# A change to a kernel

A Trainium2 kernel in raw Bass. Each change is traced through the code before it is run; then its result is given, and at the end why.

## The inputs

From the reference program:

~~~python
kernel_name = 'mk_conv_seq_d1_conv_nchw512_e7a863'
_drawn_inputs = setup_inputs
def setup_inputs(seed: int = 0):
    np.random.seed(seed)
    _w = jnp.asarray
    def _rec_inputs():
        import jax
        import jax.numpy as jnp
        _gk = jax.random.key(seed)
        x = -0.0001732 + 1 * jax.random.normal(jax.random.fold_in(_gk, 1), (4, 512, 48, 48), jnp.float32)
        return x
    x = _rec_inputs()
    def _L0_conv_setup():
        import jax, jax.numpy as jnp
        import numpy as np
        import math
        C = 512
        N_HEADS = 8
        N_GROUPS = 32
        EPS = 1e-05
        key = jax.random.key(seed)
        k1, k2, k3 = jax.random.split(key, 3)
        B, H, W = (4, 48, 48)
        x = jax.random.normal(k1, (B, C, H, W), dtype=jnp.float32)
        gn_w = jnp.ones((C,), jnp.float32)
        gn_b = jnp.zeros((C,), jnp.float32)
        qkv_w = jax.random.normal(k2, (3 * C, C), jnp.float32) * (1.0 / math.sqrt(C))
        qkv_b = jnp.zeros((3 * C,), jnp.float32)
        proj_w = jax.random.normal(k3, (C, C), jnp.float32) * (1.0 / math.sqrt(C))
        proj_b = jnp.zeros((C,), jnp.float32)
        return {'x': x, 'gn_w': gn_w, 'gn_b': gn_b, 'qkv_w': qkv_w, 'qkv_b': qkv_b, 'proj_w': proj_w, 'proj_b': proj_b}
    _L0_conv_all = _L0_conv_setup()
    _L0_conv_in = {k: v for k, v in _L0_conv_all.items() if k in ('gn_w', 'gn_b', 'qkv_w', 'qkv_b', 'proj_w', 'proj_b', )}
    del _L0_conv_all
    return {
        "x": x,
        "L0_conv_gn_w": _L0_conv_in["gn_w"],
        "L0_conv_gn_b": _L0_conv_in["gn_b"],
        "L0_conv_qkv_w": _L0_conv_in["qkv_w"],
        "L0_conv_qkv_b": _L0_conv_in["qkv_b"],
        "L0_conv_proj_w": _L0_conv_in["proj_w"],
        "L0_conv_proj_b": _L0_conv_in["proj_b"],
    }
def setup_inputs(seed=0):
    import zlib
    import numpy as np
    out = dict(_drawn_inputs(seed))
    spreads = {'L0_conv_gn_w': (1.0, 0.2),
     'L0_conv_gn_b': (0.0, 0.1),
     'L0_conv_qkv_b': (0.0, 0.1),
     'L0_conv_proj_b': (0.0, 0.1)}
    factors = {}
    for name, (base, spread) in spreads.items():
        noise = np.random.default_rng([zlib.crc32(name.encode()), seed]).standard_normal(out[name].shape)
        drawn = base * np.exp(spread * noise) if base else spread * noise
        out[name] = jnp.asarray(drawn.astype(out[name].dtype))
    for name, factor in factors.items():
        out[name] = (out[name] * factor).astype(out[name].dtype)
    return out
~~~

## The kernel

This version passes the check below. Parts that the changes do not touch are left out, as marked.

~~~python
import concourse.bass as bass
from concourse import mybir
from contextlib import ExitStack
def attention_block_program(nc, x, gn_w, gn_b, wqkv_t, bqk, bv, wproj_t, bproj, att, out):
    fp32 = mybir.dt.float32
    fp32r = mybir.dt.float32r
    ALU = mybir.AluOpType
    ACT = mybir.ActivationFunctionType
    AX = mybir.AxisListType
    B, C, T = x.shape
    H = 8
    D = C // H
    CT = C // 128
# ... lines 14 to 16 left out
    PAIRS = H // 2
    N = 384
    CH = T // N
    QT = N // 128
    KT = T // 128
# ... lines 22 to 28 left out
    VG = KT // 3
# ... lines 30 to 32 left out
    XPARTS = 3
    XW = T // XPARTS
    XITEMS = CT * XPARTS
    PIECES = 4
    FIN_AFTER = 2
    AHEAD = KT + 6
    UNIT_KEYS = (256, 512)
    EARLY_Q = 2
    PROBS_PRIMED = AHEAD + 1
    INNER, LAST = range(2)
    PARTS = 4
    SPREAD = (((0, 0, 2), (1, 2, 4)), ((3, 0, 1), (4, 1, 2), (5, 2, 4)), ((6, 0, 1), (7, 1, 2), (8, 2, 4)))
    LAST_OWN_Q = (((0, 0, 2), (1, 2, 4)), ((3, 0, 2), (4, 2, 4)), ((5, 0, 2), (6, 2, 4)), ((7, 0, 2), (8, 2, 4)))
    FINAL_OWN_Q = (((0, 0, 2), (1, 2, 4)), ((4, 0, 1), (6, 1, 2), (8, 2, 3), (10, 3, 4)),
                   ((12, 0, 1), (14, 1, 2), (16, 2, 3), (18, 3, 4)), ((21, 0, 1), (23, 1, 2), (25, 2, 3), (27, 3, 4)))
    LAST_RUNS = ((13, (1, 1, 2)), (16, (1, 1, 1, 1)),
                 *((r + d, n) for r in (21, 30, 39) for d, n in ((0, (1, 1, 2)), (3, (1, 1, 2)), (6, (2, 2)))),
                 *((r, (2, 2)) for r in (48, 50, 52)))
# ... lines 51 to 56 stand in the diff
    def kind_of(p):
        return LAST if p == PAIRS - 1 else INNER
    def batch_plan(more_batches):
        before, after = ([[] for _ in range(PAIRS * SLOTS)] for _ in range(2))
        def whole(at, s, key):
            at[s].append((key, 0, PARTS))
        for p in range(PAIRS):
            s0, kind = p * SLOTS, kind_of(p)
            own_q = [("q", p, c) for c in range(EARLY_Q, CH)]
            next_k = [("k", p + 1, c) for c in range(CH)]
            next_q = [("q", p + 1, c) for c in range(EARLY_Q)]
            next_v = [("v", p + 1, g) for g in range(VG)]
            if kind == INNER:
                for n, key in enumerate(own_q + next_k + next_q + next_v):
                    for s, a, b in SPREAD[n % 3]:
                        before[s0 + n // 3 * BLOCK_SLOTS + s].append((key, a, b))
            else:
                for key, parts in zip(own_q, LAST_OWN_Q if more_batches else FINAL_OWN_Q):
                    for s, a, b in parts:
                        before[s0 + s].append((key, a, b))
                if more_batches:
                    for key, (s, parts) in zip(next_k + next_q + next_v, LAST_RUNS):
                        done = 0
                        for n in parts:
                            before[s0 + s].append((key, done, done + n))
                            s, done = s + 1, done + n
            if p == PAIRS - 2 and more_batches:
                whole(before, s0 + MEAN_SLOT, ("groupmean", PAIRS, 0))
                whole(before, s0 + VAR_SLOT, ("groupvar", PAIRS, 0))
# ... lines 86 to 89 left out
    def completed(items):
        return [key for key, _, b in items if b == PARTS]
    PLANS = [batch_plan(True), batch_plan(False)]
    TAIL = ("finish", PAIRS - 1, CH - 1)
    def stream_uses(plan):
        before, after = plan
        keys = [k for i in range(PAIRS * SLOTS) for k in completed(before[i] + after[i])] + [TAIL]
        return {k: n for n, k in enumerate(keys)}
    USES = [stream_uses(plan) for plan in PLANS]
    def prep_numbers(keys):
        return {k: n for n, k in enumerate(k for k in keys if k[0] in "qk")}
# ... lines 101 to 117 stand in the diff
    FIRST_UNITS = [k for k in FIRST if k[0] == "aux"]
    def first_count(bank):
        return sum(1 for k, _ in FIRST_USES.values() if k == bank)
    def use(b, last, key):
        return 0, first_count(0) + len(USES[0]) * b + USES[last][key]
    def prep_number(b, last, key):
        return len(FIRST_PREPS) + len(PREPS[0]) * b + PREPS[last][key]
    def unit_at(s, last):
        u = s + AHEAD
# ... lines 127 to 129 left out
    neg_rows = nc.dram_tensor("neg_rows", (2 * QT, 128), fp32, kind="Internal").ap()
    def ends_block(unit):
        _, qt, kc = unit
        return kc == CH - 1 and qt % QT == QT - 1
    def block_of(unit):
        p, qt, _ = unit
        return p * CH + qt // QT
    with ExitStack() as ctx:
        def sb(name, shape, dt=fp32):
            return ctx.enter_context(nc.sbuf_tensor(name, shape, dt))
        def sem(name):
            return ctx.enter_context(nc.semaphore(name))
        q_hi = sb("q_hi", [128, T], fp32r)
        q_lo = sb("q_lo", [128, T], fp32r)
        k_hi = [sb(f"k_hi{i}", [128, T], fp32r) for i in range(2)]
        k_lo = [sb(f"k_lo{i}", [128, T], fp32r) for i in range(2)]
        seeds = [sb(f"seeds{i}", [128, 2 * N]) for i in range(2)]
        xn = sb("xn", [128, CT, T])
        xtile = sb("xtile", [128, XPARTS, XW])
# ... lines 149 to 156 left out
        wq = sb("wq", [128, CT, 128])
        wk = sb("wk", [128, CT, 128])
        wv = sb("wv", [128, CT, 128])
        wproj_hi = sb("wproj_hi", [128, CT, C], fp32r)
        wproj_lo = sb("wproj_lo", [128, CT, C], fp32r)
# ... lines 162 to 164 left out
        groups = sb("groups", [128, 128])
        ones = sb("ones", [128, D])
# ... lines 167 to 169 left out
        bias_q = sb("bias_q", [128, H])
        bias_k = sb("bias_k", [128, H])
        spare = sb("spare", [128, 1])
        warm = sb("warm", [128, 1])
# ... lines 174 to 178 left out
        gw, gb, pb, bvs = cols(0), cols(1), cols(2), cols(3)
        next_a, next_b, res_a, res_b = cols(4), cols(5), cols(6), cols(7)
# ... lines 181 to 183 left out
        def unit_keys(kc):
            start = kc // 2 * sum(UNIT_KEYS) + kc % 2 * UNIT_KEYS[0]
            return slice(start, start + UNIT_KEYS[kc % 2])
        def head(e):
            return slice(e * D, (e + 1) * D)
        def pair_bias(bias, p):
            return bias[:, p % PAIRS * 2:p % PAIRS * 2 + 1]
# ... lines 191 to 198 left out
        att_raw = [four(xtile[:, :, :].rearrange("p a b -> p (a b)")), att_raw1[:, :, :]]
        att_hi = [att_hi0[:, :, :], four(k_hi[last_keys])]
        att_lo = [att_lo0[:, :, :], four(k_lo[last_keys])]
        wproj_full = xtile[:, :, :].rearrange("p a b -> p (a b)")[:, 0:CT * C].rearrange("p (k n) -> p k n", n=C)
        scores = ctx.enter_context(nc.psum_tensor("scores", [128, 2, 2, 512], fp32))
        oacc = ctx.enter_context(nc.psum_tensor("oacc", [128, 512], fp32))
        aux_banks = ctx.enter_context(nc.psum_tensor("aux_banks", [128, 2, 512], fp32))
        pool_bank = ctx.enter_context(nc.psum_tensor("pool_bank", [128, 512], fp32))
        def bank(u):
            k = u[0]
            return pool_bank[:, :] if k == 0 else scores[:, (k - 1) // 2, (k - 1) % 2, :]
        consts_in = sem("consts_in")
        wproj_in = sem("wproj_in")
        wproj_hi_ready = sem("wproj_hi_ready")
        wproj_lo_ready = sem("wproj_lo_ready")
        wq_in = sem("wq_in")
        wk_in = sem("wk_in")
        wv_in = sem("wv_in")
        x_in = [sem(f"x_in{i}") for i in range(XPARTS)]
        x0_in = [sem(f"x0_in{i}") for i in range(CT)]
        consts_made = sem("consts_made")
        masks_filled = sem("masks_filled")
        stats_taken = sem("stats_taken")
        stats_done = sem("stats_done")
        dev_ready = sem("dev_ready")
        root_ready = sem("root_ready")
        coefs_ready = sem("coefs_ready")
        shift_ready = sem("shift_ready")
# ... lines 227 to 232 stand in the diff
        aux_full = sem("aux_full")
        aux_done = sem("aux_done")
        negated = sem("negated")
        neg_ready = sem("neg_ready")
        neg_out = sem("neg_out")
# ... lines 238 to 250 left out
        att_hi_ready = sem("att_hi_ready")
        att_lo_ready = sem("att_lo_ready")
# ... lines 253 to 256 left out
        stored = [sem(f"stored{i}") for i in range(2)]
        block = ctx.enter_context(nc.Block())
        def first_batch(k):
            return k == 0
        def wait_full(engine, u):
            engine.wait_ge(bank_full[u[0]], u[1] + 1)
        def wait_free(engine, u):
            engine.wait_ge(bank_free[u[0]], u[1] + 1)
        def units_done(b, s):
            return AHEAD + BSTEPS * b + s + 1
        def fin_steps(j):
            t = GS * (BLOCK_SLOTS * (j + 1) + FIN_AFTER) + GS
            return [t, t + 1, t + 2, t + 4]
        def pieces_at():
            at = {}
            for p in range(PAIRS):
                for j in range(CH):
                    if (p, j) != (PAIRS - 1, CH - 1):
                        for i, t in enumerate(fin_steps(j)):
                            at.setdefault(p * STEPS + t, []).append((p * CH + j, i))
# ... lines 277 to 284 left out
        STATS_STEPS = {STATS_S0 + STATS_AT + STATS_EVERY * n: n for n in range(XITEMS)}
        NORM_STEPS = {LAST_S0 + NORM_AT + NORM_EVERY * n: n for n in range(XITEMS)}
        @block.sync
        def _(sp):
# ... lines 289 to 292 left out
            def load_x(b, m):
                if m < XITEMS:
                    i, part = m // XPARTS, m % XPARTS
                else:
                    part, i = (m - XITEMS) // CT, (m - XITEMS) % CT
                buf = m % XPARTS
                sp.dma_start(xtile[:, buf, :], x[bass.ds(b, 1), i * 128:(i + 1) * 128, part * XW:(part + 1) * XW]
                             .rearrange("b c t -> (b c) t")).then_inc(x_in[buf], 16)
            def send_max(n, blk):
                par = blk % 2
                sp.wait_ge(neg_ready, n + 1)
                for i in range(4):
                    sp.dma_start(neg_rows[:, 32 * i:32 * (i + 1)],
                                 neg_cols[32 * i:32 * i + 2 * QT, :]).then_inc(neg_out, 16)
                sp.wait_ge(neg_out, 64 * (n + 1))
                if n >= 2:
                    sp.wait_ge(seeded, PRIMED + KT * (n - 1))
                sp.dma_start(seeds[par][:, :], neg_rows.rearrange("r q -> (r q)").partition_broadcast(128))\
                  .then_inc(seeds_in[par], 16)
# ... lines 312 to 315 left out
            def stream(b, last):
                before, _ = PLANS[last]
                nb = b + 1
                for s in range(BSTEPS):
                    p, t = s // STEPS, s % STEPS
                    kind = kind_of(p)
                    if s == STATS_S0 and not last:
                        sp.wait_ge(xn_ready, XITEMS * (b + 1))
                        for m in range(XPARTS):
                            load_x(nb, m)
                    if s in STATS_STEPS and not last:
                        n = STATS_STEPS[s]
                        sp.wait_ge(stats_taken, XITEMS * (b + 1) + n + 1)
                        load_x(nb, n + XPARTS)
                    if s in NORM_STEPS and not last and NORM_STEPS[s] + XPARTS < XITEMS:
                        n = NORM_STEPS[s]
                        sp.wait_ge(xn_ready, XITEMS * (b + 1) + n + 1)
                        load_x(nb, XITEMS + n + XPARTS)
                    unit = unit_at(s, last)
                    if unit is not None and ends_block(unit):
                        blk = block_of(unit)
                        send_max(BLOCKS * b + blk, blk)
                    if s in PUT_AT:
                        blk = PUT_AT[s]
                        put_block(b, blk)
                        if blk == BLOCKS - 4:
                            sp.wait_ge(xn_ready, XITEMS * (b + 1 if last else b + 2))
                            sp.wait_ge(att_out, PRIMED + 16 * (BLOCKS * b + blk + 1))
                            load_att(b, 0)
                            load_att(b, 1)
                        elif blk == BLOCKS - 2:
                            sp.wait_ge(att_out, PRIMED + 16 * (BLOCKS * b + blk + 1))
                            load_next_att(b, 0)
                    if s % GS < GS - 1:
                        continue
                    for key in completed(before[s // GS]):
                        if key == ("q", p, CH - 1) and not (last and p == PAIRS - 1):
                            wait_full(sp, use(b, last, key))
                            load_weights(wq, (p + 1) % PAIRS, 0, wq_in)
                        elif key == ("k", p + 1, CH - 1) and not (last and p >= PAIRS - 2):
                            wait_full(sp, use(b, last, key))
                            load_weights(wk, (p + 2) % PAIRS, D, wk_in)
                        elif key == ("v", p + 1, VG - 1) and not (last and p >= PAIRS - 2):
                            wait_full(sp, use(b, last, key))
                            load_weights(wv, (p + 2) % PAIRS, 2 * D, wv_in)
            def load_att(b, tc):
                i = tc % 2
                sp.dma_start(att_raw[i], att[:, :, chunk(tc)].rearrange("k c t -> c k t")).then_inc(att_back[i], 16)
            def load_next_att(b, tc):
                sp.wait_ge(att_lo_ready, CT * (CH * b + tc + 1))
# ... lines 366 to 386 left out
            for s in (att_out, stored[0], stored[1]):
                sp.sem_inc(s, PRIMED)
            for i in range(CT):
                sp.dma_start(xn[:, i, :], x[0, i * 128:(i + 1) * 128, :]).then_inc(x0_in[i], 16)
            load_weights(wk, 0, D, wk_in)
            load_weights(wq, 0, 0, wq_in)
            for dst, src in ((gw, gn_w), (gb, gn_b), (pb, bproj), (bvs, bv)):
                sp.dma_start(dst, src).then_inc(consts_in, 16)
            for dst, r in ((bias_q, 0), (bias_k, D)):
                for e in range(2):
                    sp.dma_start(dst[head(e), 0:H - e], bqk[r:r + D, e:H]).then_inc(consts_in, 16)
            load_weights(wv, 0, 2 * D, wv_in)
# ... lines 399 to 407 stand in the diff
                projection(b)
            for b in range(B):
                batch(b, b == B - 1)
            for i in range(2):
# ... lines 412 to 415 left out
            for signal in (wq_in, wk_in, wv_in):
                sp.wait_ge(signal, 32 * PAIRS * B)
        @block.tensor
        def _(pe):
            mm = nc.tensor.matmul
            def bank_for(u):
                if u[1] > 0:
                    pe.wait_ge(bank_free[u[0]], u[1])
                return bank(u)
            def filled(ins, u):
                ins.then_inc(bank_full[u[0]], 1)
            def prep(w, c, u, since=0, until=PARTS):
                to = bank(u) if since else bank_for(u)
                for k in range(CT * since // PARTS, CT * until // PARTS):
                    for e in range(2):
                        last = mm(to[head(e), 0:N], w[:, k, head(e)], xn[:, k, chunk(c)],
                                  start=(k == 0), stop=(k == CT - 1))
                if until == PARTS:
                    filled(last, u)
            def v_group(vg, u, since=0, until=PARTS):
                to = bank(u) if since else bank_for(u)
                for n in range(3 * CT * since // PARTS, 3 * CT * until // PARTS):
                    i, k = n // CT, n % CT
                    for half in range(2):
                        t0 = (3 * vg + i) * 128 + half * D
                        last = mm(to[head(half), i * 128:(i + 1) * 128], xn[:, k, t0:t0 + D],
                                  wv[:, k, :], start=(k == 0), stop=(k == CT - 1))
                if until == PARTS:
                    filled(last, u)
            def max_unit(n, p, qt, kc):
                if n > 0:
                    pe.wait_ge(aux_done, n)
                for e in range(2):
                    last = mm(aux_banks[:, e, 0:UNIT_KEYS[kc % 2]], q_hi[head(e), qt * 128:(qt + 1) * 128],
# ... lines 450 to 457 left out
            def finish(b, blk, u):
                pe.wait_ge(added, PRIMED + ADDS * (BLOCKS * b + blk + 1))
                to = bank_for(u)
# ... lines 461 to 464 left out
            def make_scores(s, b):
# ... lines 466 to 470 left out
                for n, (ks, qs) in enumerate(((k_hi[par], q_hi), (k_lo[par], q_hi), (k_hi[par], q_lo))):
                    for e in range(2):
                        last = mm(slot[:, e, :], ks[head(e), keys], qs[head(e), queries],
                                  start=False, stop=(n == 2), skip_group_check=True)
                last.then_inc(scores_full, 1)
            def open_banks():
                for slot in range(2):
                    for e in range(2):
                        last = mm(scores[:, slot, e, 0:N], k_hi[0][head(e), 0:128], q_hi[head(e), chunk(0)],
                                  start=True, stop=True)
                last.then_inc(banks_opened, 1)
            def make_pv(s, b, last):
                p, t = s // STEPS, s % STEPS
                kt = t % KT
                if t == 0 and p > 0:
                    wait_free(pe, use(b, last, ("v", p, VG - 1)))
# ... lines 487 to 489 left out
                for e in range(2):
                    ins = mm(oacc[head(e), 0:N], vals[p % 2][:, kt, head(e)],
                             prob(s)[:, e * N:(e + 1) * N], start=(kt == 0), stop=(kt == KT - 1))
                ins.then_inc(pv_done, 1)
            def unit_of_step(s, b, last):
# ... lines 495 to 497 left out
                p, qt, kc = unit
                if kc == 0 and qt % QT == 0:
                    if qt == 0:
                        wait_free(pe, use(b, last, ("k", p, CH - 1)))
                    wait_free(pe, use(b, last, ("q", p, qt // QT)))
                max_unit(AHEAD + BSTEPS * b + s, p, qt, kc)
            def behind(key, since, until, b, last):
# ... lines 505 to 507 left out
                if kind == "q":
                    if since == 0:
                        pe.wait_ge(wq_in, 32 * (pairs + 1))
                    prep(wq, i, u, since, until)
                elif kind == "k":
                    if since == 0:
                        pe.wait_ge(wk_in, 32 * (pairs + 1))
                    if p == PAIRS and i % 2 == 0:
                        pe.wait_ge(xn_ready, XITEMS * (b + 1) + CT * (i // 2 + 1))
                    prep(wk, i, u, since, until)
                elif kind == "v":
                    if since == 0:
                        pe.wait_ge(wv_in, 32 * (pairs + 1))
                    v_group(i, u, since, until)
                elif kind == "finish":
                    finish(b, p * CH + i, u)
                elif kind == "groupmean":
# ... lines 525 to 527 left out
            def stream(b, last):
                before, after = PLANS[last]
                for i in range(PAIRS * SLOTS):
# ... lines 531 to 535 left out
                    for key, since, until in before[i]:
                        behind(key, since, until, b, last)
# ... lines 538 to 540 left out
                    for key, since, until in after[i]:
                        behind(key, since, until, b, last)
                make_pv(BSTEPS - 2, b, last)
                make_pv(BSTEPS - 1, b, last)
            def projection(b, last):
                pe.wait_ge(wproj_lo_ready, 1)
                for tc in range(CH):
                    i = tc % 2
                    if tc == 2:
                        finish(b, BLOCKS - 1, use(b, last, TAIL))
                        if not last:
                            wait_free(pe, use(b, last, ("v", PAIRS, VG - 1)))
                    for low in range(2):
                        pe.wait_ge(att_lo_ready if low else att_hi_ready, CT * (CH * b + tc + 1))
                        products = ([(wproj_hi, att_lo[i])] if low
                                    else [(wproj_hi, att_hi[i]), (wproj_lo, att_hi[i])])
                        for ot in range(CT):
                            n = tc * CT + ot
                            if not low and n >= 4:
                                pe.wait_ge(proj_saved, PRIMED + PJ * b + n - 3)
                            for w, a in products:
                                for k in range(CT):
                                    ins = mm(scores[:, n // 2 % 2, n % 2, 0:N], w[:, k, ot * 128:(ot + 1) * 128],
                                             a[:, k, :], start=(not low and w is wproj_hi and k == 0),
# ... lines 565 to 597 stand in the diff
                    if i == 0:
                        wait_free(pe, FIRST_USES["k", 0, j])
                    max_unit(units, 0, i, j)
                    units += 1
            for k in range(FIRST_BANKS):
                pe.wait_ge(bank_free[k], first_count(k))
# ... lines 604 to 610 left out
        def _(act):
            a = nc.scalar.activation
            def high_part(dst, c, bias, u):
                wait_full(act, u)
                a(dst[:, chunk(c)], bank(u)[:, 0:N], ACT.Identity, bias=bias).then_inc(hi_ready, 1)
            def v_group(dst, vg, u):
                wait_full(act, u)
                a(dst[:, 3 * vg:3 * vg + 3, :], bank(u)[:, 0:3 * 128].rearrange("p (t c) -> p t c", c=128),
                  ACT.Copy).then_inc(bank_free[u[0]], 1)
# ... lines 620 to 622 left out
            def normalize(n, k):
                part, i = n // CT, n % CT
                to = xn[:, i, part * XW:(part + 1) * XW]
                tile = to
                if not first_batch(k):
                    tile = xtile[:, n % XPARTS, :]
                    act.wait_ge(x_in[n % XPARTS], 16 * (2 * CT * (k - 1) + (XITEMS + n) // XPARTS + 1))
                act.wait_ge(coefs_ready, k + 1)
                a(to, tile, ACT.Identity, scale=next_a[:, i:i + 1], bias=next_b[:, i:i + 1]).then_inc(xn_ready, 1)
            def save_o(b, blk):
                act.wait_ge(pv_done, PRIMED + BSTEPS * b + KT * (blk + 1))
                act.wait_ge(o_normed, PRIMED + BLOCKS * b + blk)
                a(o_raw[:, :], oacc[:, 0:N], ACT.Copy).then_inc(o_saved, 1)
# ... lines 636 to 643 stand in the diff
                if s == RING // 2:
                    for i in range(2):
                        act.wait_ge(stored[i], PRIMED + 16 * (CH // 2) * b)
                if s >= RING:
                    gone = s - RING
# ... lines 649 to 651 left out
                a(prob(s).rearrange("p (h n) -> p h n", n=N), scores[:, s % 2, :, 0:N], ACT.Exp,
                  scale=SCALE).then_inc(probs_ready, 1)
            def seed(s, b, since=None):
# ... lines 655 to 657 left out
                if s < 2:
                    act.wait_ge(banks_opened, 1)
                    act.wait_ge(proj_saved, since)
                else:
                    act.wait_ge(probs_ready, PROBS_PRIMED + BSTEPS * b + s - 1)
                a(scores[:, s % 2, :, 0:N], seeds[blk % 2][:, :].rearrange("p (e n) -> p e n", n=N),
                  ACT.Copy).then_inc(seeded, 1)
            def behind(key, b, last):
                kind, p, i = key
                u = use(b, last, key)
                if kind == "q":
                    high_part(q_hi, i, pair_bias(bias_q, p), u)
                elif kind == "k":
                    high_part(k_hi[p % 2], i, pair_bias(bias_k, p), u)
                elif kind == "v":
                    v_group(vals[p % 2], i, u)
                elif kind == "groupvar":
                    sqrt(u)
            def stream(b, last):
                before, after = PLANS[last]
                for i in range(PAIRS * SLOTS):
# ... lines 679 to 682 left out
                    for key in completed(before[i]):
# ... lines 684 to 686 left out
                    for key in completed(after[i]):
                        behind(key, b, last)
                    for s in range(GS * i, GS * i + GS):
                        if s in NORM_STEPS and not last:
                            if NORM_STEPS[s] == 0:
                                wait_full(act, use(b, last, ("q", PAIRS - 1, CH - 1)))
                            normalize(NORM_STEPS[s], b + 1)
# ... lines 694 to 697 left out
            def projection(b, last):
                att_high(b, 1)
                act.wait_ge(res_coefs_ready, b + 1)
                for n in range(PJ):
# ... lines 702 to 706 left out
                    a(proj_sb[:, n % 8, :], scores[:, n // 2 % 2, n % 2, 0:N], ACT.Identity,
                      bias=res_b[:, n % CT:n % CT + 1]).then_inc(proj_saved, 1)
# ... lines 709 to 711 left out
                        seed(0, b + 1, PRIMED + PJ * b + n + 1)
                    if n == PJ - 1 and not last:
                        seed(1, b + 1, PRIMED + PJ * b + n + 1)
            act.sem_inc(probs_ready, PROBS_PRIMED)
            for s in (o_saved, proj_saved, seeded):
# ... lines 717 to 724 stand in the diff
                    high_part(q_hi, j, pair_bias(bias_q, 0), u)
                elif kind == "k":
                    high_part(k_hi[0], j, pair_bias(bias_k, 0), u)
                elif kind == "v":
                    v_group(vals[0], j, u)
                    if j == 0:
# ... lines 731 to 740 stand in the diff
                batch(b, b == B - 1)
        @block.vector
        def _(dve):
            v = nc.vector
            NORM_LINKS = 7
            def low_part(hi, lo, c, bias, u, n):
                dve.wait_ge(hi_ready, n + 1)
                v.scalar_tensor_tensor(lo[:, chunk(c)], bank(u)[:, 0:N], bias, hi[:, chunk(c)].bitcast(fp32),
                                       ALU.add, ALU.subtract).then_inc(bank_free[u[0]], 1)
            def unit_max(n, qt, kc, rows_negated):
                dve.wait_ge(aux_full, n + 1)
                if kc == 0 and qt % QT == 0 and rows_negated is not None:
                    dve.wait_ge(neg_ready, rows_negated)
                v.tensor_reduce(maxima[:, :, qt, kc], aux_banks[:, :, 0:UNIT_KEYS[kc % 2]], AX.X, ALU.max)\
                    .then_inc(aux_done, 1)
            def negate_max(j, n, sent):
                dve.wait_ge(aux_done, n)
                v.tensor_reduce(neg_max[:, 0:2 * QT].rearrange("p (e t) -> p e t", t=QT),
                                maxima[:, :, QT * j:QT * (j + 1), :], AX.X, ALU.max, negate=True)\
# ... lines 760 to 766 left out
            def take_stats(n, k):
                i, part = n // XPARTS, n % XPARTS
                if first_batch(k):
                    tile = xn[:, i, part * XW:(part + 1) * XW]
                    if part == 0:
                        dve.wait_ge(x0_in[i], 16)
                else:
                    tile = xtile[:, part, :]
                    dve.wait_ge(x_in[part], 16 * (2 * CT * (k - 1) + i + 1))
                if part == 0 and (i or not first_batch(k)):
                    dve.wait_ge(stats_done, CT * k + i)
                for c in range(2):
                    last = v.bn_stats(stats[:, 2 * part + c, :], tile[:, c * N:(c + 1) * N])
                last.then_inc(stats_taken, 1)
                if part == XPARTS - 1:
                    dve.wait_ge(stats_taken, XPARTS * (CT * k + i + 1))
# ... lines 783 to 787 left out
            def deviations(k, u):
                at = NORM_LINKS * k
                wait_full(dve, u)
                if not first_batch(k):
                    dve.wait_ge(coefs_ready, k)
                v.tensor_tensor(dev, meanvar[:, :, 0], bank(u)[:, 0:CT], ALU.subtract)
                v.tensor_copy(gmean, bank(u)[:, 0:CT]).then_inc(bank_free[u[0]], 1)
                wait_free(dve, u)
                link(v.tensor_tensor(inv, dev, dev, ALU.mult), at + 1)
                v.tensor_tensor(tmp, inv, meanvar[:, :, 1], ALU.add).then_inc(dev_ready, 1)
            def group_variance(u):
                wait_full(dve, u)
                v.tensor_scalar_add(gvar, bank(u)[:, 0:CT], EPS).then_inc(bank_free[u[0]], 1)
            def coefs(k, part):
                at = NORM_LINKS * k + 1
                if 0 < part < COEF_PARTS - 1:
                    dve.wait_ge(chain, at + part)
# ... lines 805 to 808 left out
                elif part == 1:
                    v.tensor_tensor(tmp, inv, inv, ALU.mult).then_inc(chain, 1)
                elif part == 2:
                    v.tensor_tensor(tmp, tmp, gvar, ALU.mult).then_inc(chain, 1)
                elif part == 3:
                    v.tensor_scalar(tmp, tmp, -0.5, 1.5, ALU.mult, ALU.add).then_inc(chain, 1)
                elif part == 4:
                    v.tensor_tensor(inv, inv, tmp, ALU.mult).then_inc(chain, 1)
                elif part == 5:
                    if not first_batch(k):
                        dve.wait_ge(res_coefs_ready, k)
                    v.tensor_tensor(next_a, inv, gw, ALU.mult).then_inc(chain, 1)
                elif part == 6:
                    v.tensor_tensor(tmp, gmean, next_a, ALU.mult).then_inc(shift_ready, 1)
                else:
                    dve.wait_ge(shift_ready, k + 1)
                    v.tensor_tensor(next_b, gb, tmp, ALU.subtract).then_inc(coefs_ready, 1)
            def take_recip(b, blk, u, piece):
                n = BLOCKS * b + blk
                if piece == 0:
                    wait_full(dve, u)
                    dve.wait_ge(cols_ready, PRIMED + n)
                    v.transpose(turned[:, :], bank(u)[:, 0:N]).then_inc(bank_free[u[0]], 1)
                elif piece == 1:
# ... lines 833 to 836 left out
                elif piece == 2:
# ... lines 838 to 842 left out
                else:
                    dve.wait_ge(recip_ready, PRIMED + n + 1)
                    dve.wait_ge(o_saved, PRIMED + n + 1)
                    dve.wait_ge(att_out, PRIMED + 16 * n)
                    v.tensor_tensor(o_norm[:, :], o_raw[:, :], recip[:, :], ALU.mult).then_inc(o_normed, 1)
# ... lines 848 to 855 stand in the diff
                    return
                p, qt, kc = unit
                rows = CH * (PAIRS * b + p) + qt // QT
                unit_max(AHEAD + BSTEPS * b + s, qt, kc, rows)
                if ends_block(unit):
                    negate_max(qt // QT, units_done(b, s), rows)
            def behind(key, b, last):
                kind, p, i = key
                u = use(b, last, key)
                if kind == "q":
                    low_part(q_hi, q_lo, i, pair_bias(bias_q, p), u, prep_number(b, last, key))
                elif kind == "k":
                    low_part(k_hi[p % 2], k_lo[p % 2], i, pair_bias(bias_k, p), u,
                             prep_number(b, last, key))
                elif kind == "groupmean":
                    deviations(b + 1, u)
                elif kind == "groupvar":
                    group_variance(u)
            def low_parts(items):
                return [key for key in completed(items) if key[0] in "qk"]
            def stream(b, last):
                before, _ = PLANS[last]
                for i in range(PAIRS * SLOTS + 1):
                    for s in range(GS * i, min(GS * i + GS, BSTEPS)):
# ... lines 880 to 883 left out
                        for blk, piece in PIECES_AT.get(s, ()):
# ... lines 885 to 890 left out
                    else:
                        for key in completed(before[i]):
# ... lines 893 to 899 left out
            def projection(b, last):
                att_low(b, 1)
                for n in range(PJ):
                    tc, ot = n // CT, n % CT
                    i = tc % 2
                    if (tc, ot) == (2, 0):
                        for piece in range(PIECES):
                            take_recip(b, BLOCKS - 1, use(b, last, TAIL), piece)
                    if ot == 0 and 0 < tc < CH - 1:
                        att_low(b, tc + 1)
                    if ot == 0:
                        dve.wait_ge(xres_in[i], 16 * (CH // 2 * b + tc // 2 + 1))
                    dve.wait_ge(proj_saved, PRIMED + PJ * b + n + 1)
                    tile = xres(i)[:, ot, :]
                    v.scalar_tensor_tensor(tile, tile, res_a[:, ot:ot + 1], proj_sb[:, n % 8, :],
                                           ALU.mult, ALU.add).then_inc(out_ready, 1)
            for s in (o_normed, out_ready, cols_ready, recip_ready):
                dve.sem_inc(s, PRIMED)
            v.memset(ones[:, :], 1.0).then_inc(consts_made, 1)
            v.memset(neg_max[:, :], 0.0).then_inc(consts_made, 1)
            for n in range(XITEMS):
                take_stats(n, 0)
            deviations(0, FIRST_USES["groupmean", 0, 0])
            group_variance(FIRST_USES["groupvar", 0, 0])
# ... lines 924 to 952 stand in the diff
                projection(b, last)
            for b in range(B):
                batch(b, b == B - 1)
        @block.gpsimd
        def _(pool):
            gp = nc.gpsimd
            def add(s, b):
# ... lines 960 to 964 left out
                if kt == 1:
                    if blk >= 2:
                        pool.wait_ge(o_normed, PRIMED + BLOCKS * b + blk - 1)
                    gp.tensor_tensor(acc, prob(s - 1), prob(s), ALU.add).then_inc(added, 1)
                else:
                    pool.wait_ge(added, PRIMED + ADDS * (BLOCKS * b + blk) + kt - 1)
                    gp.tensor_tensor(acc, acc, prob(s), ALU.add).then_inc(added, 1)
            pool.sem_inc(added, PRIMED)
            gp.memset(groups[:, :], 1.0 / GROUP).then_inc(masks_filled, 1)
            pool.wait_ge(masks_filled, 1)
            gv = groups[:, :].rearrange("p (g c) -> p g c", c=GROUP)
# ... lines 976 to 979 left out
            gp.affine_select(out=gv, in_=gv, compare_op=ALU.is_ge, fill=0.0, base=GROUP - 1,
                             pattern=[[GROUP, 128 // GROUP], [0, GROUP]], channel_multiplier=-1)\
              .then_inc(consts_made, 2)
            def batch(b):
                pool.wait_ge(o_normed, PRIMED + BLOCKS * b)
                for s in range(BSTEPS):
                    add(s, b)
            for b in range(B):
                batch(b)
def kernel(**inputs):
# ... lines 990 to 994 left out
    B, C, HH, WW = x.shape
    H, CT = 8, C // 128
    D = C // H
# ... lines 998 to 1019 left out
~~~

## The check

Each version is built for the chip and then run in the instruction-level simulator with its race detector on. The run must end, and the outputs must be finite and agree with the reference within bounds. A version can fail by a data race, a semaphore race, a deadlock, NaN or inf, wrong values, a read of memory that it has not written, or a refusal by the build. The simulator fills memory that was never written with NaN and refuses most reads of bytes that still belong to an earlier tile.

## Change 1, to the kernel above

~~~diff
--- before.py
+++ after.py
@@ -51,6 +51,7 @@
     STATS_AT, STATS_EVERY = 30, 2
     MEAN_SLOT, VAR_SLOT, COEF_SLOT = 29, 38, 41
     COEF_PARTS = 8
+    SHARE = 2
     NORM_AT, NORM_EVERY = 18, 2
     COEF_SLOTS = [(PAIRS - 2) * SLOTS + COEF_SLOT + n for n in range(COEF_PARTS)]
     SPLIT_AT = 43
@@ -101,17 +102,20 @@
     PREPS = [prep_numbers(uses) for uses in USES]
     FIRST_BANKS = 5
     def first_order():
-        order = [("groupmean", 0, 0), ("groupvar", 0, 0), ("bias", 0, 0), ("k", 0, 0), ("q", 0, 0)]
-        for kc in range(CH):
-            if kc + 1 < CH:
-                order.append(("k", 0, kc + 1))
-            order.append(("aux", 0, kc))
-            order.append(("v", 0, kc))
-            order += [("aux", qt, kc) for qt in range(1, QT)]
-        for c in range(1, EARLY_Q):
-            order.append(("q", 0, c))
-        return order + [("aux", u // CH, u % CH) for u in range(QT * CH, AHEAD)]
-    FIRST = first_order()
+        def quarters(kind, *cs):
+            return [((kind, 0, c), a, a + 1) for c in cs for a in range(PARTS)]
+        between = (quarters("k", 2, 3) + quarters("v", 0) + quarters("k", 4, 5) + quarters("v", 1) +
+                   quarters("q", *range(1, EARLY_Q)) + quarters("v", *range(2, VG)))
+        units = [("aux", qt, kc) for kc in range(CH) for qt in range(QT)]
+        units += [("aux", u // CH, u % CH) for u in range(QT * CH, AHEAD)]
+        order = [(key, 0, PARTS) for key in (("groupmean", 0, 0), ("groupvar", 0, 0), ("k", 0, 0), ("q", 0, 0),
+                                             ("k", 0, 1))]
+        for n, key in enumerate(units):
+            order.append((key, 0, PARTS))
+            order += between[2 * n:2 * n + 2]
+        return order
+    FIRST_ITEMS = first_order()
+    FIRST = completed(FIRST_ITEMS)
     FIRST_USES = {k: (n % FIRST_BANKS, n // FIRST_BANKS)
                   for n, k in enumerate(k for k in FIRST if k[0] != "aux")}
     FIRST_PREPS = prep_numbers(FIRST_USES)
@@ -227,6 +231,7 @@
         res_coefs_ready = sem("res_coefs_ready")
         chain = sem("chain")
         xn_ready = sem("xn_ready")
+        xn_first = sem("xn_first")
         bank_full = [sem(f"bank_full{i}") for i in range(FIRST_BANKS)]
         bank_free = [sem(f"bank_free{i}") for i in range(FIRST_BANKS)]
         hi_ready = sem("hi_ready")
@@ -399,9 +404,9 @@
             sp.dma_start(wproj_full, wproj_t.rearrange("(k c) n -> c k n", c=128)).then_inc(wproj_in, 16)
             wait_full(sp, FIRST_USES["k", 0, CH - 1])
             load_weights(wk, 1, D, wk_in)
+            send_max(0, 0)
             wait_full(sp, FIRST_USES["v", 0, VG - 1])
             load_weights(wv, 1, 2 * D, wv_in)
-            send_max(0, 0)
             sp.wait_ge(wproj_lo_ready, 1)
             def batch(b, last):
                 stream(b, last)
@@ -565,33 +570,34 @@
                                              stop=(low == 1 and k == CT - 1))
                             if low:
                                 ins.then_inc(proj_full, 1)
+            def keep_busy(n):
+                for _ in range(n):
+                    mm(aux_banks[:, 0, 0:128], groups[:, :], groups[:, :], start=True, stop=True)
+            def tiles_made(part):
+                pe.wait_ge(xn_ready, SHARE * (part + 1))
+                pe.wait_ge(xn_first, (CT - SHARE) * (part + 1))
             pe.sem_inc(pv_done, PRIMED)
             pe.wait_ge(consts_made, 4)
             units = 0
-            for key in FIRST:
+            keep_busy(40)
+            for key, since, until in FIRST_ITEMS:
                 kind, i, j = key
                 u = FIRST_USES.get(key)
                 if kind == "groupmean":
                     group_mean(0, u)
                 elif kind == "groupvar":
                     group_var(0, u)
-                elif kind == "bias":
-                    pe.wait_ge(wproj_in, 16)
-                    pe.wait_ge(consts_in, 128)
-                    to = bank_for(u)
-                    for ot in range(CT):
-                        for k in range(CT):
-                            last = mm(to[:, ot:ot + 1], wproj_full[:, k, ot * 128:(ot + 1) * 128], bvs[:, k:k + 1],
-                                      start=(k == 0), stop=(k == CT - 1))
-                    filled(last, u)
+                    keep_busy(14)
                 elif kind in ("q", "k"):
-                    pe.wait_ge(wq_in if kind == "q" else wk_in, 32)
-                    pe.wait_ge(xn_ready, CT * (j // 2 + 1))
-                    prep(wq if kind == "q" else wk, j, u)
+                    if since == 0:
+                        pe.wait_ge(wq_in if kind == "q" else wk_in, 32)
+                        tiles_made(j // 2)
+                    prep(wq if kind == "q" else wk, j, u, since, until)
                 elif kind == "v":
-                    pe.wait_ge(wv_in, 32)
-                    pe.wait_ge(xn_ready, CT * (j // 2 + 1))
-                    v_group(j, u)
+                    if since == 0:
+                        pe.wait_ge(wv_in, 32)
+                        tiles_made(j // 2)
+                    v_group(j, u, since, until)
                 else:
                     if j == 0 and i % QT == 0:
                         wait_free(pe, FIRST_USES["q", 0, i // QT])
@@ -636,8 +642,9 @@
             def att_high(b, tc, rows=slice(0, CT)):
                 i = tc % 2
                 act.wait_ge(att_back[i], 16 * (CH // 2 * b + tc // 2 + 1))
-                a(att_hi[i][:, rows, :], att_raw[i][:, rows, :], ACT.Copy)\
-                    .then_inc(att_hi_ready, rows.stop - rows.start)
+                for k in range(rows.start, rows.stop):
+                    a(att_hi[i][:, k, :], att_raw[i][:, k, :], ACT.Identity, bias=bvs[:, k:k + 1])\
+                        .then_inc(att_hi_ready, 1)
             def exponentials(s, b):
                 if s == 0:
                     act.wait_ge(out_ready, PRIMED + PJ * b)
@@ -717,8 +724,13 @@
                 act.sem_inc(s, PRIMED)
             sqrt(FIRST_USES["groupvar", 0, 0])
             for n in range(XITEMS):
-                normalize(n, 0)
+                if n % CT < SHARE:
+                    normalize(n, 0)
+            act.wait_ge(xn_first, XPARTS * (CT - SHARE))
+            act.sem_inc(xn_ready, XPARTS * (CT - SHARE))
             act.wait_ge(consts_in, 128)
+            act.wait_ge(consts_made, 4)
+            a(warm[:, :], ones[:, 0:1], ACT.Exp)
             for kind, i, j in FIRST:
                 u = FIRST_USES.get((kind, i, j))
                 if kind == "q":
@@ -731,10 +743,10 @@
                         act.wait_ge(wproj_in, 16)
                         a(wproj_hi[:, :, :], wproj_full, ACT.Copy).then_inc(wproj_hi_ready, 1)
             def batch(b, last):
-                a(warm[:, :], ones[:, 0:1], ACT.Exp)
+                if b > 0:
+                    a(warm[:, :], ones[:, 0:1], ACT.Exp)
                 stream(b, last)
                 projection(b, last)
-            act.wait_ge(consts_made, 4)
             for s in range(2):
                 seed(s, 0, PRIMED)
             for b in range(B):
@@ -848,8 +860,10 @@
             def att_low(b, tc, rows=slice(0, CT)):
                 i = tc % 2
                 dve.wait_ge(att_hi_ready, CT * (CH * b + tc) + rows.stop)
-                v.tensor_tensor(att_lo[i][:, rows, :], att_raw[i][:, rows, :], att_hi[i][:, rows, :].bitcast(fp32),
-                                ALU.subtract).then_inc(att_lo_ready, rows.stop - rows.start)
+                for k in range(rows.start, rows.stop):
+                    v.scalar_tensor_tensor(att_lo[i][:, k, :], att_raw[i][:, k, :], bvs[:, k:k + 1],
+                                           att_hi[i][:, k, :].bitcast(fp32), ALU.add, ALU.subtract)\
+                        .then_inc(att_lo_ready, 1)
             def unit_of_step(s, b, last):
                 unit = unit_at(s, last)
                 if unit is None:
@@ -924,29 +938,43 @@
             dve.wait_ge(consts_in, 128)
             for part in range(COEF_PARTS):
                 coefs(0, part)
-            u = FIRST_USES["bias", 0, 0]
-            wait_full(dve, u)
-            v.tensor_tensor(pb, pb, bank(u)[:, 0:CT], ALU.add).then_inc(bank_free[u[0]], 1)
+            dve.wait_ge(coefs_ready, 1)
+            for n in range(XITEMS):
+                part, i = n // CT, n % CT
+                if i >= SHARE:
+                    tile = xn[:, i, part * XW:(part + 1) * XW]
+                    v.tensor_scalar(tile, tile, next_a[:, i:i + 1], next_b[:, i:i + 1], ALU.mult, ALU.add)\
+                        .then_inc(xn_first, 1)
+            def first_low(kind, j):
+                u, n = FIRST_USES[kind, 0, j], FIRST_PREPS[kind, 0, j]
+                if kind == "q":
+                    low_part(q_hi, q_lo, j, pair_bias(bias_q, 0), u, n)
+                else:
+                    low_part(k_hi[0], k_lo[0], j, pair_bias(bias_k, 0), u, n)
             units = 0
+            waiting = []
             for kind, i, j in FIRST:
-                u = FIRST_USES.get((kind, i, j))
-                if kind == "q":
-                    low_part(q_hi, q_lo, j, pair_bias(bias_q, 0), u, FIRST_PREPS[kind, i, j])
-                elif kind == "k":
-                    low_part(k_hi[0], k_lo[0], j, pair_bias(bias_k, 0), u, FIRST_PREPS[kind, i, j])
+                if kind in ("q", "k"):
+                    waiting.append((kind, j))
                 elif kind == "aux":
+                    if units == 0:
+                        for key in waiting:
+                            first_low(*key)
+                        waiting = []
                     unit_max(units, i, j, None)
                     units += 1
+                    for key in waiting:
+                        first_low(*key)
+                    waiting = []
                     if units == QT * CH:
                         negate_max(0, units, None)
-            dve.wait_ge(wproj_hi_ready, 1)
-            v.tensor_tensor(wproj_lo[:, :, :], wproj_full, wproj_hi[:, :, :].bitcast(fp32),
-                            ALU.subtract).then_inc(wproj_lo_ready, 1)
+                        dve.wait_ge(wproj_hi_ready, 1)
+                        v.tensor_tensor(wproj_lo[:, :, :], wproj_full, wproj_hi[:, :, :].bitcast(fp32),
+                                        ALU.subtract).then_inc(wproj_lo_ready, 1)
             def batch(b, last):
                 dve.wait_ge(coefs_ready, b + 1)
                 dve.wait_ge(out_ready, PRIMED + PJ * b)
                 dve.wait_ge(proj_saved, PRIMED + PJ * b)
-                wait_free(dve, FIRST_USES["bias", 0, 0])
                 v.tensor_copy(res_a, next_a)
                 v.tensor_tensor(res_b, next_b, pb, ALU.add).then_inc(res_coefs_ready, 1)
                 stream(b, last)
~~~

### Trace

1. Hunks in order.
 - `SHARE = 2` is a new constant.
 - `first_order` now yields (key, since, until) items, without "bias" and with quartered preps. `FIRST` is their completed list.
 - New semaphore `xn_first`.
 - SP: `send_max(0, 0)` moves ahead of the wait on the last "v".
 - PE: `keep_busy` writes `aux_banks[:, 0, 0:128]`. `tiles_made` waits on two semaphores. The bias product is gone and preps run in parts.
 - ACT `att_high`: four Identity ops with bias `bvs`.
 - ACT prologue: half of the normalizing, a wait on `xn_first`, `sem_inc(xn_ready, 6)`, and `warm` and the `consts_made` wait moved up.
 - DVE `att_low`: four `scalar_tensor_tensor`.
 - DVE prologue: the other half of the normalizing in place, low parts delayed behind maxima, `wproj_lo` moved up, the `pb` update and its waits removed.

2. Sizes: T=2304, CT=4, CH=6, QT=3, KT=18, VG=6, AHEAD=24, XW=768, XITEMS=12. There are 18 + 6 = 24 units, so `between` can place 48 quarters. It holds k2,k3,v0,k4,k5,v1,q1,v2..v5, which is 11 keys or 44 quarters. Nothing is dropped. Completion points by unit n are k2:1, k3:3, v0:5, k4:7, k5:9, v1:11, q1:13, v2:15, v5:21. Only one quartered key is open at a time.

3. Does each unit find its keys? The unit slices are kc0 0..256, kc1 256..768, kc2 768..1024, kc3 1024..1536, kc4 1536..1792, kc5 1792..2304. kc2 first runs at n=6 and needs k2. kc3 runs at n=9 and needs k2 and k3. kc4 at n=12 needs k4, and kc5 at n=15 needs k4 and k5. Each is complete in time, and `wait_free(pe, FIRST_USES["k", 0, j])` guards it at i=0. Unit 18 is (3,0) and waits for q1, complete at n=13.

4. Bank rotation: gm(0,0), gv(1,0), k0(2,0), q0(3,0), k1(4,0), k2(0,1), k3(1,1), v0(2,1), k4(3,1), k5(4,1), v1(0,2), q1(1,2), v2(2,2), v3(3,2), v4(4,2), v5(0,3). `first_count` is 4 for bank 0 and 3 for the others. `use` and the closing PE waits compute from the same table, so losing "bias" leaves no stale number. A quarter with `since > 0` skips `bank_for`, and its first quarter took the bank. `filled` fires only on the last quarter.

5. Can the delayed low parts lock up? DVE does k0,q0,k1 before maximum 0. PE issues those three preps before unit 0, so their full signals come. k2 is queued and split after maximum 2, and PE first waits for it at unit 6. k3 follows maximum 4 (needed at 9), k4 maximum 8 (needed at 12), k5 maximum 10 (needed at 15), q1 maximum 14 (needed at 18). Bank reuse agrees: v1 needs k2 freed and q1 needs k3 freed, both earlier. `FIRST_PREPS` and the ACT loop use the same q/k order, so `hi_ready` numbers match. No key remains in `waiting` at the end, because q1 is the last.

6. `wproj_lo` sits after maximum 17 and waits for `wproj_hi_ready`. ACT raises that after v0, complete at n=5 and independent of maximum 18. `wproj_in` is a load issued before SP's waits. No cycle appears. SP's `send_max` needs `neg_ready` from the same place. PE needs neither new wk nor wv until after FIRST, so the moved send only delays the wv load. That load still waits for v5 full, so the WAR on `wv` stays closed.

7. `keep_busy` reads `groups` after `pe.wait_ge(consts_made, 4)`: two DVE memsets plus two from the pool make exactly four. It writes aux bank 0 only. DVE reads that bank only after `aux_full`, raised by `max_unit`, which follows in PE order. The second burst of 14 also precedes unit 0. The Trainium skill's PSUM page says matmuls complete in program order, so no other engine meets this write. Its start flag clears only aux bank 0, where no group is open.

8. In-place normalizing on DVE: `tile` is fp32 SBUF with two [128,1] fp32 scalars, which is legal. `dve.wait_ge(coefs_ready, 1)` orders `next_b`. `next_a` was ordered earlier through `chain` before part 6. Statistics on the same bytes finished through `stats_taken` waits before the coefficients. Input and output coincide exactly, so port halves do not overwrite unread data. ACT touches i=0,1 and DVE i=2,3. PE waits 2,4,6 on both semaphores by `j // 2`, and chunks 2p, 2p+1 lie in part p. Batch 1's ACT overwrite follows `act.wait_ge(xn_first, 6)`.

9. `act.sem_inc(xn_ready, 6)`: could it satisfy PE's waits for 2, 4 or 6 ahead of a normalize? In program order it comes after ACT's six normalizes, and the total is 12 as SP and later waits require. The PSUM page warns that a standalone sequencer increment does not prove earlier engine work complete. Estimated, DVE's six tiles take about 3 us and ACT's six about 5 us, so nothing but ACT's own order holds this increment back. PE's wait of 6 for part 2 comes only after many preps and units. Waits at 12 and above need every increment. Whether the simulator lets this increment pass pending activations is not on the printed lines, so the suspicion stays open. It is a possible semaphore race rather than a shown one.

10. Bias algebra: softmax rows sum to one, so adding bv to the normalized attention before the projection equals the removed product in `pb`. `bvs[:, k:k+1]` matches channel block k of `att_raw`. High is the rounded (raw + bv), and low is (raw + bv) - high in fp32. Both readers waited for `consts_in` 128, which is eight loads of 16. `pb` now comes straight from its load, and DVE holds the same wait before `res_b`.

11. Counts for `att_hi_ready` and `att_lo_ready` still rise by rows, one per instruction in order. `att_low` waits for `rows.stop`, and full totals remain 4 per chunk. SP's reload waits for the complete low count. The stacked operands all start at partition 0, so the quadrant hang does not apply. The rows used by hidden callers are slices in the same form.

12. Moved `warm`: it reads `ones` after `consts_made` 4, and no separate wait is needed before `seed`. The removed `wait_free` on bias goes with the removed use. `keep_busy` and `tiles_made` are defined before their first call.

13. Weighing: the schedule, the banks, the bias algebra and the new in-place writes close. The riskiest new access is PE reading `xn` tiles written by two engines, closed for DVE by `pe.wait_ge(xn_first, (CT - SHARE) * (part + 1))` and for ACT by the `xn_ready` wait. The latter leans on ACT's increment order in step 9. The forecast is a pass, with a semaphore race as the leading alternative.

Verdict before the run: it passes the check (chance of passing: 70 in 100).

### Result

The version failed with a semaphore race.

~~~text
SemaphoreRace: Activation (I-30400) increments semaphore 124:xn_ready from 6 to 12 and is not ordered after PE (I-1530)'s wait for it >= 2, which can be met by Activation (I-30388) (incremented it to 1), Activation (I-30390) (incremented it to 2) and also by this update: on hardware the wait may pass after either.
~~~

## Trying a fix

Step 9 suspected this: `act.sem_inc(xn_ready, XPARTS * (CT - SHARE))` is the update from 6 to 12, and PE's wait for 2 is `tiles_made(0)`. ACT must first wait for its own six counted increments, which orders the update behind waits for 2, 4 and 6.

~~~diff
--- before.py
+++ after.py
@@ -727,4 +727,5 @@
                 if n % CT < SHARE:
                     normalize(n, 0)
+            act.wait_ge(xn_ready, XPARTS * SHARE)
             act.wait_ge(xn_first, XPARTS * (CT - SHARE))
             act.sem_inc(xn_ready, XPARTS * (CT - SHARE))
~~~

Six normalize activations raise `xn_ready` to exactly 6, so the new wait is met without PE and cannot lock up. The increment then follows everything PE's waits for 2, 4 and 6 count, and the total stays 12. `xn_first` rises by one on DVE alone, so it has no such bulk update. The remaining risk is a second fault in the moved prologue or the bias rewrite that this race hid; the printed counts show none. Chance of passing: 86 in 100.

The patched version passed the check.

The run confirms that one wait on ACT's own six activations ends the race; the patched version was not run on a chip. This cures the fault, since the activations have completed before the increment. It gives up ACT issuing past unfinished ones. The try's "behind waits for 2, 4 and 6" is wrong: the new wait orders the update after the increments that those waits count, not after the waits themselves. Its "ACT must first wait" is too strong: leaving `xn_ready` to activations and lowering the later counts would also end this race. The forecast's "met without PE" is false: `normalize` waits for `coefs_ready`, which needs PE's group mean.

## Why change 1 failed

For a wait for at least a count, an increment outside that count is safe when it is ordered after the wait or after the increments that the wait counted. That is how such waits work; the message names only the first of the two orders. Before the change each increment was attached to a `normalize` activation, so the later ones came after the counted ones.

On a chip the harm is real: as the PSUM page of the Trainium skill says, the sequencer waits only for earlier instructions to be dispatched. The bulk update could let PE read raw `xn` tiles. Whether timing hits it was not run.

The trace in hindsight. The forecast was wrong at step 9. It quoted the increment, cited the sequencer warning, estimated that ACT would lag DVE, and then left the suspicion open as "possible". It made the case hang on how the simulator treats pending activations. The needed question was whether the update is ordered after PE's wait, or else after the activations that the wait counts. The printed lines answer both: the one wait between the normalizes and the update is on `xn_first`, which DVE raises.

Step 9 also dwelt on the wait of 6 for part 2, though the wait for 2 in part 0 already shows the fault. Step 13 called the ACT side of `xn` closed while step 9 stood open.

To carry over. When a change adds a standalone `sem_inc` to make up a count on a semaphore that other instructions also raise, list every smaller wait on it. For each, look for a path to that increment from the wait, or from the completion of the increments that it counts. If there is neither, an update large enough to stand in for a counted one can meet the wait, and issue order after the real producers does not supply the missing order.
